# A change to a kernel

A Trainium2 kernel in raw Bass. Each change is traced through the code before it is run; then its result is given, and at the end why.

## The inputs

From the reference program:

~~~python
kernel_name = 'mk_gnn_preln_d2_gnn_r32_e87aa8'
~~~

The reference program's inputs, by name, type and shape:

~~~text
x: float32 [3125, 96]
src: int32 [53125]
dst: int32 [53125]
edge_attr_32: float32 [53125, 32]
L0_gnn_W: float32 [96, 96]
L0_gnn_B: float32 [96, 96]
L1_gnn_We: float32 [32, 96]
L1_gnn_be: float32 [96]
L1_gnn_W1: float32 [96, 96]
L1_gnn_b1: float32 [96]
L1_gnn_W2: float32 [96, 96]
L1_gnn_b2: float32 [96]
L1_gnn_gamma: float32 [96]
L1_gnn_beta: float32 [96]
~~~

## The kernel

This version passes the check below. Parts that the changes do not touch are left out, as marked.

~~~python
import concourse.bass as bass
from concourse import mybir
from contextlib import ExitStack
N_NODES = 3125
FEAT = 96
EDGE_FEAT = 32
N_EDGES = 53125
TILE = 128
TILES_PER_GROUP = 8
GROUP = TILE * TILES_PER_GROUP
N_GROUPS = -(-N_EDGES // GROUP)
N_TILES = N_GROUPS * TILES_PER_GROUP
# ... lines 13 to 15 left out
SLOTS = 4
ROUNDS = N_GROUPS // SLOTS
WINDOW = 80
N_WINDOWS = -(-N_NODES // WINDOW)
DENSE_K = SLOTS - 1
SRC_BUFFERS = 4
# ... lines 22 to 27 stand in the diff
assert N_GROUPS % EDGE_SLOTS == 0
PARTS = 125
PART_SPANS = ((0, 112), (112, PARTS))
BLOCKS = N_NODES // PARTS
ROW = FEAT + 1
BANK = 512
CHUNK_BOUNDS = (0, 5, 10, 15, 20, 22, BLOCKS)
CHUNK_COMPLETE = (3, 6, 9, 12, 12, ROUNDS)
CHUNKS = [range(b0, b1) for b0, b1 in zip(CHUNK_BOUNDS, CHUNK_BOUNDS[1:])]
N_CHUNKS = len(CHUNKS)
STARTS = [0] + sorted(set(CHUNK_COMPLETE[:-1]))
SPANS = [(r0, r1, [c for c in range(N_CHUNKS) if CHUNK_COMPLETE[c] == r0])
         for r0, r1 in zip(STARTS, STARTS[1:] + [ROUNDS])]
SELF_TERMS = ((0,), (1,), (2,), (3, 4), (5,))
SELF_SECOND = [chunks[1] for chunks in SELF_TERMS if len(chunks) > 1]
DVE_BLOCKS = 1
EPS = 1e-5
assert N_GROUPS == SLOTS * ROUNDS and BLOCKS * PARTS == N_NODES and LAST_TILE == N_TILES - 1
assert max(len(blocks) for blocks in CHUNKS) * ROW <= BANK
# ... lines 47 to 52 stand in the diff
    blocks = CHUNKS[c]
    middle = blocks.start + (len(blocks) + 1) // 2
    return range(middle, blocks.stop) if half else range(blocks.start, middle)
def gnn_two_layers(nc, x, src, dst, dst_grouped, edge_attr, w_neigh, w_self, w_edge, b_edge,
# ... lines 57 to 63 left out
    AX = mybir.AxisListType.X
# ... lines 65 to 68 left out
    with ExitStack() as ctx:
        def sb(name, shape, dt=fp32):
            return ctx.enter_context(nc.sbuf_tensor(name, shape, dt))
        def sem(name):
            return ctx.enter_context(nc.semaphore(name))
        x_sb = sb("x_sb", [PARTS, BLOCKS, FEAT])
        h1_parts = sb("h1_parts", [PARTS, BLOCKS, 3, FEAT], bf16)
        x_mid = sb("x_mid", [PARTS, BLOCKS, FEAT])
# ... lines 77 to 81 left out
        degree = sb("degree", [PARTS, BLOCKS])
        hT = sb("hT", [FEAT, N_NODES])
# ... lines 84 to 86 left out
        h2T = h2T_space[0:FEAT]
        h_rest = h2T_space[0:PARTS, 0:BLOCKS * FEAT].rearrange("p (b f) -> p b f", f=FEAT)
        sums = [sb(f"sums{layer}", [ROW, N_NODES + WINDOW]) for layer in range(2)]
# ... lines 90 to 109 left out
        message = sb("message", [TILE, TILES_PER_GROUP, FEAT])
        edges = sb("edges", [EDGE_FEAT + 1, EDGE_SLOTS, GROUP])
# ... lines 112 to 116 left out
        pull_onehot = src_onehot[0:PARTS].rearrange("p t n -> p (t n)")[:, 0:2 * BLOCKS * TILE].rearrange(
            "p (i b e) -> p i b e", i=2, b=BLOCKS)
# ... lines 119 to 125 left out
        w_neigh_sb = sb("w_neigh_sb", [ROW, ROW])
        w_self_sb = sb("w_self_sb", [FEAT, FEAT])
        w_edge_wide = sb("w_edge_wide", [EDGE_FEAT + 1, 3 * FEAT])
# ... lines 129 to 132 left out
        bn_parts = sb("bn_parts", [FEAT, 2 * N_CHUNKS, 6])
# ... lines 134 to 138 left out
        psum = ctx.enter_context(nc.psum_tensor("psum", [TILE, 8, BANK], fp32))
        window_ps = [psum[:, 0, first:first + WINDOW] for first in (0, 2 * TILE, 3 * TILE)]
# ... lines 141 to 145 left out
        pulled_ps = [psum[:, bank + 1, pulled_cols].rearrange("p (i f) -> p i f", i=3) for bank in (1, 3)]
        assert pulled_cols.stop <= BANK
        def node_ps(bank, c, width):
            bank = psum[0:PARTS, bank, :]
            return bank[:, 0:len(CHUNKS[c]) * width].rearrange("p (b f) -> p b f", f=width)
        def half_columns(c, half):
            blocks = half_blocks(c, half)
            return slice(blocks.start * PARTS, blocks.stop * PARTS)
        def half_ps(bank, c, half):
            return psum[0:FEAT, bank, 0:len(half_blocks(c, half)) * PARTS]
# ... lines 156 to 164 left out
        SUMS_BANK, RESULT_BANK = 4, 2
        mm1_banks, mm2_banks = (5, 6), (7, 5)
        def place(layer, k):
            return k if layer == 0 else k % 2
        def self_bank(c):
            return 5 if c in SELF_SECOND else 6
        def transposed_ps(layer, c, half):
            if layer == 1:
                return half_ps((3, 5, 6, 7)[(2 * c + half) % 4], c, half)
            if c in SELF_SECOND:
                first = half * len(half_blocks(c, 0)) * PARTS
                return psum[0:FEAT, 5, first:first + len(half_blocks(c, half)) * PARTS]
            return half_ps(5 + half, c, half)
        x_loaded = [sem(f"x_loaded{c}") for c in range(N_CHUNKS)]
        src_loaded = sem("src_loaded")
        dst_loaded = sem("dst_loaded")
        grp_loaded = sem("grp_loaded")
# ... lines 182 to 188 stand in the diff
        gathered = [[sem(f"gathered{layer}_{k}") for k in range(SLOTS)] for layer in range(2)]
        constants_loaded = sem("constants_loaded")
        eps_made = sem("eps_made")
        consts_made = sem("consts_made")
# ... lines 193 to 200 left out
        table_written = [sem(f"table_written{layer}") for layer in range(2)]
        transposed = sem("transposed")
        hT_copied = sem("hT_copied")
# ... lines 204 to 210 left out
        scattered = [sem(f"scattered{layer}") for layer in range(2)]
# ... lines 212 to 219 left out
        window_added = sem("window_added")
        dense_done = sem("dense_done")
        part_made = sem("part_made")
# ... lines 223 to 227 left out
        sums_done = sem("sums_done")
        neigh_done = sem("neigh_done")
        node_sums_read = sem("node_sums_read")
# ... lines 231 to 233 left out
        hT_summed = sem("hT_summed")
        mm1_done = sem("mm1_done")
        r1_ready = sem("r1_ready")
        mm2_done = sem("mm2_done")
        h2_ready = sem("h2_ready")
# ... lines 239 to 245 left out
        b1_col, b2_col, gamma_col, beta_col = (vectors[:, i:i + 1] for i in range(4))
# ... lines 247 to 249 left out
        def _(sp):
# ... lines 251 to 266 left out
            with sp.Fori(1, N_GROUPS // EDGE_SLOTS) as n:
                for k in range(EDGE_SLOTS):
                    sp.wait_ge(edge_terms, (n - 1) * EDGE_SLOTS + k + 1)
# ... lines 270 to 272 left out
            for c in range(N_CHUNKS):
                sp.wait_ge(out_ready, c + 1)
                for p0, p1 in PART_SPANS:
                    sp.dma_start(node_major(out)[p0:p1, chunk_blocks(c)],
                                 x_mid[p0:p1, chunk_blocks(c)]).then_inc(out_written, 16)
# ... lines 278 to 280 left out
        def _(pool):
            nc.gpsimd.memset(gate_in[:], 0).then_inc(gate_passed, 1)
            pool.wait_ge(gate_passed, 1)
            nc.gpsimd.memset(edges[EDGE_FEAT:, :, :], 1.0).then_inc(sums_cleared, 1)
            for layer in range(2):
                pool.wait_ge(sums_cleared, layer + 1)
                nc.gpsimd.memset(sums[layer][:], 0.0).then_inc(sums_cleared, 1)
            def gather_group(layer, r, k, tiles=TILES_PER_GROUP):
                if k % 2 == 0:
                    pool.wait_ge(gate_passed, (layer * N_GROUPS + r * SLOTS + k) // 2 + 1)
                    pool.wait_ge(slot_ready, layer * N_GROUPS + r * SLOTS + k + 2)
                    nc.gpsimd.tensor_tensor(gate_out[:], gate_in[:], gate_in[:],
                                            ALU.add).then_inc(gate_passed, 1)
                for j in range(tiles):
                    nc.gpsimd.indirect_dma_start(
                        out=rows[:, k, j, 0:FEAT], out_offset=None, in_=tables[layer],
                        in_offset=bass.IndirectOffsetOnAxis(ap=slot_idx[:, k, j:j + 1], axis=0),
                    ).then_inc(gathered[layer][k], 16)
            pool.wait_ge(table_written[0], 32 * N_CHUNKS)
# ... lines 300 to 308 left out
            with pool.Else():
                with pool.Fori(1, ROUNDS) as r:
                    for k in range(DENSE_K):
                        gather_group(0, r, k)
            pool.wait_ge(table_written[1], 32 * N_CHUNKS)
            with pool.If(odd):
                with pool.Fori(0, ROUNDS) as r:
# ... lines 316 to 324 stand in the diff
            def chained(instruction):
                steps[0] += 1
                instruction.then_inc(dve_step, 1)
                dve.wait_ge(dve_step, steps[0])
            def statistics(features, c):
                blocks = CHUNKS[c]
                for b in blocks:
                    last = nc.vector.bn_stats(block_stats[:, b], features[:, b])
                chained(last)
                for b in blocks:
                    last = nc.vector.bn_aggr(mean_var[:, b], block_stats[:, b])
                last.then_inc(var_ready, 1)
            def normalise(features, c, layer):
                here = chunk_blocks(c)
                dve.wait_ge(std_ready, layer * N_CHUNKS + c + 1)
                chained(nc.vector.reciprocal(rstd[:, here], rstd[:, here]))
                nc.vector.scalar_tensor_tensor(neg_mean_rstd[:, here], mean_var[:, here, 0], -1.0, rstd[:, here],
                                               ALU.mult, ALU.mult).then_inc(std_inv, 1)
                own = CHUNKS[c][:DVE_BLOCKS]
                for b in own:
                    last = nc.vector.tensor_scalar(h[:, b], features[:, b], mean_var[:, b, 0:1], 0.0,
                                                   ALU.subtract, ALU.max)
                chained(last)
                for b in own:
                    last = nc.vector.tensor_scalar(h[:, b], h[:, b], rstd[:, b:b + 1], None, ALU.mult)
                last.then_inc(h_dve, 1)
# ... lines 351 to 358 left out
            nc.vector.drain().then_inc(src_onehot_free, SRC_BUFFERS)
            nc.vector.drain().then_inc(consts_made, 1)
# ... lines 361 to 369 left out
            nc.vector.tensor_copy(slot_idx[:].rearrange("p s t -> p (s t)"),
                                  src_idx[:, 0:SLOTS * TILES_PER_GROUP]).then_inc(slot_ready, SLOTS)
            chained(nc.vector.tensor_reduce(grp_max[:], grp_i[:], AX, ALU.max))
            dve.wait_ge(constants_loaded, 16)
            nc.vector.tensor_scalar(grp_diag[:], identity[0:N_GROUPS, 0:N_GROUPS], grp_min[:], None,
                                    ALU.mult).then_inc(diag_ready, 1)
# ... lines 376 to 378 left out
            nc.vector.tensor_tensor(grp_odd[:], grp_odd[:], grp_early[:], ALU.add).then_inc(diag_ready, 1)
# ... lines 380 to 392 left out
            nc.vector.drain().then_inc(routing_ready, 1)
# ... lines 394 to 404 left out
            for j in range(SRC_BUFFERS):
                tile = DENSE_K * TILES_PER_GROUP + j
                source_onehot(slice(tile, tile + 1), j)
            def add_self_terms(chunks):
                for c in chunks:
# ... lines 410 to 433 stand in the diff
                shape = [PARTS, BLOCKS, TILE]
                nc.vector.tensor_tensor(
                    pull_onehot[:, k % 2],
                    pulled_src[:, k, :].rearrange("p (o e) -> p o e", o=1).to_broadcast(shape),
                    own_nodes[0:PARTS].rearrange("p (b o) -> p b o", o=1).to_broadcast(shape),
                    ALU.is_equal).then_inc(pull_onehots, 1)
            def split_h1(i, c):
                here = chunk_blocks(c)
# ... lines 442 to 444 left out
            def add_window(layer, start, made):
                window = sums[layer][:, bass.ds(start, WINDOW)]
                return nc.vector.tensor_tensor(window, window, made[0:ROW], ALU.add)
            def dense_onehots(r, tiles):
                group = r * SLOTS + DENSE_K
# ... lines 450 to 452 left out
                for j in tiles:
                    dve.wait_ge(src_onehot_free, r * TILES_PER_GROUP + j + 1)
                    source_onehot(bass.ds(group * TILES_PER_GROUP + j, 1), j)
            def split_features(i):
                dve.wait_ge(part_made, i + 1)
                nc.vector.tensor_tensor(h_rest[:], (h, h_rest)[i][:], h_parts[i][:, :, 0:FEAT],
                                        ALU.subtract).then_inc(rest_made, 1)
            def dense_round(r, span=None):
                begins = span is not None
                first, last = begins and r == 0, begins and r == ROUNDS - 1
# ... lines 463 to 469 left out
                else:
                    dense_onehots(r, range(SRC_BUFFERS, TILES_PER_GROUP))
                    group_onehot(0, r, 0)
                    group_onehot(0, r, 1)
                    scatter_group(0, r - 1, DENSE_K - 1, general=False)
                    if begins:
                        complete_sums()
                scatter_group(0, r, 0, general=False, first=first)
# ... lines 478 to 487 stand in the diff
                dve.wait_ge(dense_done, r + 1)
                dve.wait_ge(window_added, r * SLOTS + 2)
                add_window(0, start, dense_ps).then_inc(window_added, 1)
                nc.vector.drain().then_inc(slot_ready, 1)
                for c in chunks:
# ... lines 493 to 497 left out
            def refill_slot(group, k):
                nc.vector.tensor_copy(
                    slot_idx[:, k, :],
                    src_idx[:, bass.ds((group + SLOTS) * TILES_PER_GROUP, TILES_PER_GROUP)]
                ).then_inc(slot_ready, 1)
            def group_onehot(layer, r, k):
                group_tiles = bass.ds((r * SLOTS + k) * TILES_PER_GROUP, TILES_PER_GROUP)
# ... lines 505 to 532 stand in the diff
                        nc.vector.tensor_tensor(
                            dst_pass[:], dst_f[:, group_tiles],
                            windows_f[:, bass.ds(w, 1)].to_broadcast([TILE, TILES_PER_GROUP]),
                            ALU.subtract).then_inc(pass_shifted, 1)
                        dve.wait_ge(pass_shifted, passes + 1)
# ... lines 538 to 577 stand in the diff
            def complete_sums():
                chained(nc.vector.drain())
                nc.vector.drain().then_inc(sums_done, 1)
            def run_layer(layer, general):
                if general:
                    if layer == 0:
                        add_self_terms(range(N_CHUNKS))
                    with dve.Fori(0, ROUNDS) as r:
                        for k in range(SLOTS):
                            scatter_group(layer, r, k, general=True)
                    if layer == 0:
# ... lines 589 to 595 stand in the diff
                        if r0 + 1 < r1:
                            with dve.Fori(r0 + 1, r1) as r:
# ... lines 598 to 604 stand in the diff
                        split_h1(i, N_CHUNKS - 1)
# ... lines 606 to 620 stand in the diff
                    run_layer(layer, general=True)
                after = steps[0]
                steps[0] = before
                with dve.Else():
                    run_layer(layer, general=False)
                assert steps[0] == after
            dve.wait_ge(h2_ready, 2 * N_CHUNKS)
            nc.vector.bn_aggr(bn[:], bn_parts[:].rearrange("f c s -> f (c s)")).then_inc(bn_var, 1)
# ... lines 629 to 633 left out
            for c in range(N_CHUNKS):
                dve.wait_ge(result_done, c + 1)
                nc.vector.tensor_tensor(x_mid[:, chunk_blocks(c)], x_mid[:, chunk_blocks(c)],
                                        node_ps(RESULT_BANK + c, c, FEAT), ALU.add).then_inc(out_ready, 1)
        @block.scalar
        def _(act):
# ... lines 640 to 642 left out
            act.dma_start(src_idx[:, N_TILES:], src[:, 0:SLOTS * TILES_PER_GROUP]).then_inc(src_loaded, 16)
            act.dma_start(dst_i[:], dst).then_inc(dst_loaded, 16)
            def deviations(layer, c):
                act.wait_ge(var_ready, layer * N_CHUNKS + c + 1)
                nc.scalar.activation(rstd[:, chunk_blocks(c)], mean_var[:, chunk_blocks(c), 1], ACT.Sqrt,
                                     bias=eps_col[0:PARTS]).then_inc(std_ready, 1)
            def normalise(features, layer, c):
                act.wait_ge(std_inv, layer * N_CHUNKS + c + 1)
                for b in CHUNKS[c][DVE_BLOCKS:]:
                    last = nc.scalar.activation(h[:, b], features[:, b], ACT.Relu, bias=neg_mean_rstd[:, b:b + 1],
                                                scale=rstd[:, b:b + 1])
                last.then_inc(h_act, 1)
            def copy_transposed(layer, chunks):
                for c in chunks:
                    for half in range(2):
                        halves = 2 if layer == 0 and c in SELF_SECOND else half + 1
                        act.wait_ge(transposed, 2 * (layer * N_CHUNKS + c) + halves)
                        nc.scalar.copy(hT[:, half_columns(c, half)],
                                       transposed_ps(layer, c, half)).then_inc(hT_copied, 1)
# ... lines 662 to 688 left out
            def h1_round(i, c):
# ... lines 690 to 695 left out
                nc.scalar.copy(h1_parts[:, here, i], (h if i == 0 else h_rest)[:, here]).then_inc(h1_part[i], 1)
# ... lines 697 to 702 left out
            with act.Else():
                for k in range(SLOTS):
                    act.dma_start(pulled_src[:, k, :],
                                  pulled_sources[k:k + 1].to_broadcast([PARTS, TILE])
                                  ).then_inc(pulled_src_loaded[k], 16)
# ... lines 708 to 729 left out
            def relu_messages(group):
                for half in range(2):
                    tiles = slice(MESSAGE_TILES[half].start, MESSAGE_TILES[half].stop)
                    act.wait_ge(summed, 2 * group + half + 1)
                    nc.scalar.activation(message[:, tiles], message[:, tiles], ACT.Relu).then_inc(message_ready, 1)
            def load_pulled_sources(r, k):
# ... lines 736 to 741 stand in the diff
                    nc.scalar.activation(r1T[:, half_columns(c, half)], half_ps(mm1_banks[half], c, half), ACT.Relu,
                                         bias=b1_col).then_inc(r1_ready, 1)
            act.wait_ge(weights_loaded, 16 * N_WEIGHTS)
            with act.If(odd):
                with act.Fori(0, N_GROUPS) as group:
                    relu_messages(group)
                for c in range(N_CHUNKS):
# ... lines 749 to 765 stand in the diff
            act.wait_ge(bn_ready, 1)
            act.wait_ge(mm2_done, 2 * N_CHUNKS)
            for c in range(N_CHUNKS):
                here = chunk_nodes(c)
                nc.scalar.activation(r1T[:, here], h2T[:, here], ACT.Relu, bias=bn_shift[:],
                                     scale=bn_scale[:]).then_inc(resultT_ready, 1)
        @block.tensor
        def _(pe):
            def transpose_h(layer, c):
                pe.wait_ge(h_dve, layer * N_CHUNKS + c + 1)
                pe.wait_ge(h_act, layer * N_CHUNKS + c + 1)
                for half in range(2):
                    if layer == 1 and c >= 2:
                        pe.wait_ge(hT_copied, 2 * (N_CHUNKS + c - 2) + half + 1)
                    place = transposed_ps(layer, c, half)
                    for j, b in enumerate(half_blocks(c, half)):
                        last = nc.tensor.transpose(place[:, j * PARTS:(j + 1) * PARTS], h[:, b, :],
                                                   identity[0:PARTS, 0:PARTS])
                    last.then_inc(transposed, 1)
# ... lines 785 to 789 left out
            def transpose_for_self(c):
                if c in SELF_SECOND:
                    pe.wait_ge(hT_copied, 2 * c)
# ... lines 793 to 795 left out
            def self_term(c):
                pe.wait_ge(weights_loaded, 16 * N_WEIGHTS)
                pe.wait_ge(hT_copied, 2 * (c + 1))
                for j, b in enumerate(CHUNKS[c]):
                    last = nc.tensor.matmul(node_ps(self_bank(c), c, FEAT)[:, j, :],
                                            hT[:, b * PARTS:(b + 1) * PARTS], w_self_sb[:],
                                            start=True, stop=True)
                last.then_inc(self_done, 1)
            def scatter(width, lhs, here, counter, later):
                for j in range(TILES_PER_GROUP):
                    if j in later:
                        pe.wait_ge(*later[j])
# ... lines 808 to 827 stand in the diff
                last.then_inc(edge_terms, 1)
            def scatter_group(layer, r, k, general, first=False):
                group = r * SLOTS + k
                if layer == 0:
                    lhs, lhs_there = (lambda j: rows[:, k, j, :]), (gathered[0][k], (r + 1) * 16 * TILES_PER_GROUP)
# ... lines 833 to 839 stand in the diff
                if not general:
                    pe.wait_ge(*lhs_there)
                    pe.wait_ge(onehot_ready[layer], (r * DENSE_K + k if layer == 0 else group) + 1)
                    if layer == 0 and not first:
                        pe.wait_ge(window_added, r * SLOTS + k)
                    scatter(width, lhs, place(layer, k), scattered[layer], later)
                else:
                    with pe.Fori(0, N_WINDOWS) as w:
# ... lines 848 to 874 stand in the diff
                    pe.wait_ge(src_onehot_ready, r * TILES_PER_GROUP + j + 1)
                    for first in range(0, N_NODES, BANK):
                        here = slice(first, min(first + BANK, N_NODES))
                        last = nc.tensor.matmul(counts_ps[:, here], dst_onehot[:, j, :],
                                                src_onehot[:, j % SRC_BUFFERS, here],
                                                start=(j == 0), stop=(j == TILES_PER_GROUP - 1))
                    last.then_inc(src_onehot_free, 1)
                nc.tensor.drain().then_inc(counted, 1)
            def transpose_counts(r):
                pe.wait_ge(identity_copied, 1)
                pe.wait_ge(counts_copied, r + 1)
                for n, (b0, b1_) in enumerate(countsT_chunks):
                    for b in range(b0, b1_):
                        last = nc.tensor.transpose(countsT_ps(n)[:, b - b0, :],
                                                   counts[:, b * PARTS:(b + 1) * PARTS], identity_h[:])
                last.then_inc(countsT_done, 1)
            def multiply_counts(r):
                pe.wait_ge(part_made, 3)
                pe.wait_ge(countsT_copied, r + 1)
                for b in range(BLOCKS):
                    for i, part in enumerate(h_parts):
                        last = nc.tensor.matmul(dense_ps, part[:, b, :], countsT[:, b, :],
                                                start=(b == 0 and i == 0), stop=(b == BLOCKS - 1 and i == 2))
                last.then_inc(dense_done, 1)
            def dense_round(r, span=None):
                own, complete_chunks = ((), ()) if span is None else (SELF_TERMS[span], SPANS[span][2])
                first = span == 0
                count_edges(r)
                if not first:
                    scatter_group(0, r - 1, DENSE_K - 1, general=False)
                scatter_group(0, r, 0, general=False, first=first)
                transpose_counts(r)
# ... lines 907 to 916 stand in the diff
                    self_term(c)
                multiply_counts(r)
                for c in own[1:]:
# ... lines 920 to 922 left out
            for layer in range(2):
                if layer == 1:
                    for c in range(N_CHUNKS):
                        transpose_h(1, c)
                    pe.wait_ge(hT_copied, 4 * N_CHUNKS)
                with pe.If(odd):
                    if layer == 0:
                        for c in range(N_CHUNKS):
                            transpose_for_self(c)
                            self_term(c)
                    with pe.Fori(0, ROUNDS) as r:
# ... lines 934 to 944 stand in the diff
                            if r0 + 1 < r1:
# ... lines 946 to 966 stand in the diff
                    last = nc.tensor.transpose(node_ps(RESULT_BANK + c, c, FEAT)[:, j, :],
                                               r1T[:, b * PARTS:(b + 1) * PARTS],
                                               identity[0:FEAT, 0:FEAT])
                last.then_inc(result_done, 1)
# ... lines 971 to 1013 left out
~~~

## The check

Each version is built for the chip and then run in the instruction-level simulator with its race detector on. The run must end, and the outputs must be finite and agree with the reference within bounds. A version can fail by a data race, a semaphore race, a deadlock, NaN or inf, wrong values, a read of memory that it has not written, or a refusal by the build. The simulator fills memory that was never written with NaN and refuses most reads of bytes that still belong to an earlier tile. The race detector takes semaphore waits and drains, with what follows from them, as order. Queue order serves between TensorE's matmuls and transposes, except in the row-tile case below; on another engine it does not order a compute instruction's write after an earlier compute instruction's read, whatever the distance. It also counts as data races, when nothing orders them, two engines on one PSUM bank and 32-partition quadrant, reads included; two matmuls from different row tiles of one tiling mode into one bank and quadrant; and two Pool instructions in which different Q7 cores both read or both write the same 16 partitions, the cores being counted from each operand's start partition. A wait on an engine's compute instruction covers its earlier compute instructions. Most reads of SBUF or PSUM bytes last written under another tensor's name are refused, padding included.

## Change 1, to the kernel above

~~~diff
--- before.py
+++ after.py
@@ -22,6 +22,7 @@
 SRC_PITCH = N_NODES + N_NODES % 2
 SRC_SHIFT = N_NODES // 2
 assert GROUP <= 2048 and SRC_SHIFT < 2048 and N_NODES - SRC_SHIFT < 2048
+LAST_PULLED = 0
 PULLED = TILES_PER_GROUP - 1
 EDGE_SLOTS = 2
 MESSAGE_TILES = (range(0, 5), range(5, TILES_PER_GROUP))
@@ -47,6 +48,12 @@
 CONSTANT_WIDTHS = (TILE, WINDOW, N_WINDOWS, 1, BLOCKS)
 def chunk_blocks(c):
     return slice(CHUNKS[c].start, CHUNKS[c].stop)
+def is_pulled(k, last_round):
+    return not last_round or k <= LAST_PULLED
+def next_group(r, k, ahead):
+    return (r, k + ahead) if k + ahead < SLOTS else (r + 1, k + ahead - SLOTS)
+def mlp_stages(chunks, k):
+    return [(c, stage) for i, c in enumerate(chunks) for stage in range(2) if 2 * i + stage == k]
 def chunk_nodes(c):
     return slice(CHUNKS[c].start * PARTS, CHUNKS[c].stop * PARTS)
 def half_blocks(c, half):
@@ -182,7 +189,6 @@
         weights_loaded = sem("weights_loaded")
         edges_loaded = [sem(f"edges_loaded{k}") for k in range(EDGE_SLOTS)]
         pulled_src_loaded = [sem(f"pulled_src_loaded{k}") for k in range(SLOTS)]
-        pulled_summed = sem("pulled_summed")
         pull_onehots = sem("pull_onehots")
         h1_part = [sem(f"h1_part{i}") for i in range(3)]
         h1_rest = [sem(f"h1_rest{i}") for i in range(2)]
@@ -316,9 +322,11 @@
                     for k in range(SLOTS):
                         gather_group(1, r, k)
             with pool.Else():
-                with pool.Fori(0, ROUNDS) as r:
+                with pool.Fori(0, ROUNDS - 1) as r:
                     for k in range(SLOTS):
                         gather_group(1, r, k, PULLED)
+                for k in range(SLOTS):
+                    gather_group(1, ROUNDS - 1, k, PULLED if is_pulled(k, True) else TILES_PER_GROUP)
         @block.vector
         def _(dve):
             steps = [0]
@@ -410,24 +418,20 @@
                     dve.wait_ge(self_done, c + 1)
                     nc.vector.tensor_tensor(x_mid[:, chunk_blocks(c)], x_sb[:, chunk_blocks(c)],
                                             node_ps(self_bank(c), c, FEAT), ALU.add).then_inc(self_added, 1)
-            def add_edge_terms(group, k, r, general):
-                tiles = TILES_PER_GROUP if general else PULLED
-                dve.wait_ge(gathered[1][k], (r + 1) * 16 * tiles)
+            def add_edge_terms(r, k, pulled, general):
+                group = r * SLOTS + k
+                tiles = PULLED if pulled else TILES_PER_GROUP
+                rows_before = r * 16 * (TILES_PER_GROUP if general else PULLED)
+                dve.wait_ge(gathered[1][k], rows_before + 16 * tiles)
                 dve.wait_ge(edge_terms, group + 1)
                 parity = 0 if general else k % 2
                 for half in range(2):
                     here = slice(MESSAGE_TILES[half].start, min(MESSAGE_TILES[half].stop, tiles))
                     added = nc.vector.tensor_tensor(message[:, here], rows[:, k, here, 0:FEAT],
                                                     edge_ps[parity][half][:, 0:here.stop - here.start], ALU.add)
-                    if half == 1 and not general:
-                        parts = pulled_ps[parity]
-                        nc.vector.tensor_copy(message[:, PULLED], parts[:, 1]).then_inc(pulled_summed, 1)
-                        for i in (2, 0):
-                            dve.wait_ge(pulled_summed, 2 * group + (1 if i == 2 else 2))
-                            added = nc.vector.tensor_tensor(message[:, PULLED], message[:, PULLED],
-                                                            parts[:, i], ALU.add)
-                            if i == 2:
-                                added.then_inc(pulled_summed, 1)
+                    if half == 1 and pulled:
+                        added = nc.vector.tensor_reduce(message[:, PULLED],
+                                                        pulled_ps[parity].rearrange("e i f -> e f i"), AX, ALU.add)
                     added.then_inc(summed, 1)
             def make_pull_onehot(r, k):
                 dve.wait_ge(pulled_src_loaded[k], (r + 1) * 16)
@@ -478,10 +482,10 @@
                 group_onehot(0, r, 2)
                 chunks = SPANS[span][2] if begins else []
                 for c in chunks[:1]:
-                    finish_chunk(0, c, general=False)
+                    finish_chunk(c, general=False)
                 scatter_group(0, r, 1, general=False)
                 for c in chunks[1:]:
-                    finish_chunk(0, c, general=False)
+                    finish_chunk(c, general=False)
                 for c in chunks:
                     split_h1(0, c)
                 start = group_start(r * SLOTS + DENSE_K)
@@ -505,28 +509,31 @@
                 make_onehot(dst_rel[:, group_tiles], onehot[place(layer, k)]).then_inc(onehot_ready[layer], 1)
             def group_start(group):
                 return dve.value_load(starts_i[0:1, bass.ds(group, 1)], min_val=0, max_val=N_NODES - 1)
-            def scatter_group(layer, r, k, general, first=False, last=False):
+            def message_group(r, k, last_round=False, hidden=None):
+                group = r * SLOTS + k
+                start = group_start(group)
+                add_edge_terms(r, k, is_pulled(k, last_round), general=False)
+                refill_slot(group, k)
+                if not last_round:
+                    make_pull_onehot(*next_group(r, k, 2))
+                if hidden is not None:
+                    add_hidden(hidden)
+                if k < SLOTS - 1 or not last_round:
+                    group_onehot(1, *next_group(r, k, 1))
+                dve.wait_ge(scattered[1], group + 1)
+                add_window(1, start, window_ps[place(1, k)])
+            def scatter_group(layer, r, k, general, first=False):
                 group = r * SLOTS + k
                 group_tiles = bass.ds(group * TILES_PER_GROUP, TILES_PER_GROUP)
                 if not general:
                     start = group_start(group)
-                    if layer == 1:
-                        group_onehot(layer, r, k)
                 if layer == 1:
-                    add_edge_terms(group, k, r, general)
-                    if not general:
-                        refill_slot(group, k)
-                        if k < 2:
-                            make_pull_onehot(r, k + 2)
-                        elif not last:
-                            make_pull_onehot(r + 1, k - 2)
+                    add_edge_terms(r, k, pulled=False, general=True)
                 if not general:
-                    dve.wait_ge(scattered[layer], (r * DENSE_K + k if layer == 0 else group) + 1)
-                    if layer == 0 and not first:
+                    dve.wait_ge(scattered[0], r * DENSE_K + k + 1)
+                    if not first:
                         dve.wait_ge(window_added, r * SLOTS + (3 if k == 2 else k))
-                    added = add_window(layer, start, window_ps[place(layer, k)])
-                    if layer == 0:
-                        added.then_inc(window_added, 1)
+                    add_window(0, start, window_ps[place(0, k)]).then_inc(window_added, 1)
                 else:
                     with dve.Fori(0, N_WINDOWS) as w:
                         passes = (layer * N_GROUPS + group) * N_WINDOWS + w
@@ -538,40 +545,38 @@
                         make_onehot(dst_pass[:], onehot[0]).then_inc(pass_onehot, 1)
                         dve.wait_ge(pass_scattered, passes + 1)
                         add_window(layer, w * WINDOW, window_ps[0])
-                if layer == 0 or general:
-                    refill_slot(group, k)
-            def finish_chunk(layer, c, general):
-                if layer == 1:
-                    chained(nc.vector.drain())
-                if layer == 0:
-                    here = chunk_blocks(c)
-                    sums_ps = node_ps(SUMS_BANK, c, ROW)
-                    dve.wait_ge(neigh_done, c + 1)
-                    chained(nc.vector.tensor_scalar(degree[:, here], sums_ps[:, :, FEAT], 1.0, None, ALU.max))
-                    chained(nc.vector.reciprocal(degree[:, here], degree[:, here]))
-                    for i, b in enumerate(CHUNKS[c]):
-                        last = nc.vector.scalar_tensor_tensor(
-                            x_mid[:, b], sums_ps[:, i, 0:FEAT], degree[:, b:b + 1],
-                            x_mid[:, b], ALU.mult, ALU.add)
-                    chained(last)
-                    nc.vector.drain().then_inc(node_sums_read, 1)
-                    statistics(x_mid, c)
-                    if c == 0:
-                        dve.wait_ge(table_written[0], 32 * N_CHUNKS)
-                        if not general:
-                            dve.wait_ge(part_made, 3)
-                    dve.wait_ge(transposed, 2 * (c + 1))
-                    normalise(x_mid, c, 1)
-                else:
-                    dve.wait_ge(hT_copied, 4 * N_CHUNKS)
-                    here = chunk_nodes(c)
-                    nc.vector.tensor_tensor(hT[:, here], hT[:, here], sums[1][0:FEAT, here],
-                                            ALU.add).then_inc(hT_summed, 1)
-                    for half in range(2):
-                        dve.wait_ge(mm2_done, 2 * c + half + 1)
-                        cols = h2T[:, half_columns(c, half)]
-                        chained(nc.vector.tensor_scalar(cols, half_ps(mm2_banks[half], c, half), b2_col, None, ALU.add))
-                        nc.vector.bn_stats(bn_parts[:, 2 * c + half, :], cols).then_inc(h2_ready, 1)
+                refill_slot(group, k)
+            def finish_chunk(c, general):
+                here = chunk_blocks(c)
+                sums_ps = node_ps(SUMS_BANK, c, ROW)
+                dve.wait_ge(neigh_done, c + 1)
+                chained(nc.vector.tensor_scalar(degree[:, here], sums_ps[:, :, FEAT], 1.0, None, ALU.max))
+                chained(nc.vector.reciprocal(degree[:, here], degree[:, here]))
+                for i, b in enumerate(CHUNKS[c]):
+                    last = nc.vector.scalar_tensor_tensor(
+                        x_mid[:, b], sums_ps[:, i, 0:FEAT], degree[:, b:b + 1],
+                        x_mid[:, b], ALU.mult, ALU.add)
+                chained(last)
+                nc.vector.drain().then_inc(node_sums_read, 1)
+                statistics(x_mid, c)
+                if c == 0:
+                    dve.wait_ge(table_written[0], 32 * N_CHUNKS)
+                    if not general:
+                        dve.wait_ge(part_made, 3)
+                dve.wait_ge(transposed, 2 * (c + 1))
+                normalise(x_mid, c, 1)
+            def add_aggregate(c):
+                chained(nc.vector.drain())
+                dve.wait_ge(hT_copied, 4 * N_CHUNKS)
+                here = chunk_nodes(c)
+                nc.vector.tensor_tensor(hT[:, here], hT[:, here], sums[1][0:FEAT, here],
+                                        ALU.add).then_inc(hT_summed, 1)
+            def add_hidden(c):
+                for half in range(2):
+                    dve.wait_ge(mm2_done, 2 * c + half + 1)
+                    cols = h2T[:, half_columns(c, half)]
+                    chained(nc.vector.tensor_scalar(cols, half_ps(mm2_banks[half], c, half), b2_col, None, ALU.add))
+                    nc.vector.bn_stats(bn_parts[:, 2 * c + half, :], cols).then_inc(h2_ready, 1)
             odd = dve.value_load(odd_i[0:1, 0:1], min_val=0, max_val=2 * N_GROUPS)
             dve.wait_ge(weights_loaded, 16 * N_WEIGHTS)
             dve.wait_ge(sums_cleared, 3)
@@ -589,7 +594,11 @@
                         for _ in SPANS:
                             complete_sums()
                     for c in range(N_CHUNKS):
-                        finish_chunk(layer, c, general)
+                        if layer == 0:
+                            finish_chunk(c, general)
+                        else:
+                            add_aggregate(c)
+                            add_hidden(c)
                 elif layer == 0:
                     for span, (r0, r1, chunks) in enumerate(SPANS):
                         dense_round(r0, span)
@@ -598,7 +607,8 @@
                                 dense_round(r)
                     scatter_group(0, ROUNDS - 1, DENSE_K - 1, general=False)
                     complete_sums()
-                    finish_chunk(0, N_CHUNKS - 1, general)
+                    finish_chunk(N_CHUNKS - 1, general)
+                    group_onehot(1, 0, 0)
                     for k in range(2):
                         make_pull_onehot(0, k)
                     for i in range(2):
@@ -606,15 +616,18 @@
                 else:
                     for r0, r1, chunks in SPANS:
                         for c in chunks:
-                            finish_chunk(layer, c, general)
+                            add_aggregate(c)
+                        for k in range(SLOTS):
+                            hidden = [c for c, stage in mlp_stages(chunks, k - 1) if stage == 1]
+                            message_group(r0, k, r0 == ROUNDS - 1, *hidden)
                         if r0 + 1 < r1:
-                            with dve.Fori(r0, r1) as r:
+                            with dve.Fori(r0 + 1, r1) as r:
                                 for k in range(SLOTS):
-                                    scatter_group(layer, r, k, general=False)
-                        else:
-                            for k in range(SLOTS):
-                                scatter_group(layer, r0, k, general=False, last=True)
-                    finish_chunk(layer, N_CHUNKS - 1, general)
+                                    message_group(r, k)
+                    for c, stage in mlp_stages(chunks, SLOTS - 1):
+                        add_hidden(c)
+                    add_aggregate(N_CHUNKS - 1)
+                    add_hidden(N_CHUNKS - 1)
             for layer in range(2):
                 before = steps[0]
                 with dve.If(odd):
@@ -736,6 +749,11 @@
                 act.dma_start(pulled_src[:, k, :],
                               pulled_sources[bass.ds(r * SLOTS + k, 1)].to_broadcast([PARTS, TILE])
                               ).then_inc(pulled_src_loaded[k], 16)
+            def relu_and_load(r, k, last_round=False):
+                relu_messages(r * SLOTS + k)
+                if not last_round:
+                    act.wait_ge(pull_onehots, r * SLOTS + k + 1)
+                    load_pulled_sources(r + 1, k)
             def hidden_layer(c):
                 for half in range(2):
                     act.wait_ge(mm1_done, 2 * c + half + 1)
@@ -749,17 +767,15 @@
                     hidden_layer(c)
             with act.Else():
                 for r0, r1, chunks in SPANS:
-                    for c in chunks:
-                        hidden_layer(c)
+                    for k in range(SLOTS):
+                        relu_and_load(r0, k, r0 == ROUNDS - 1)
+                        for c, stage in mlp_stages(chunks, k):
+                            if stage == 0:
+                                hidden_layer(c)
                     if r0 + 1 < r1:
-                        with act.Fori(r0, r1) as r:
+                        with act.Fori(r0 + 1, r1) as r:
                             for k in range(SLOTS):
-                                relu_messages(r * SLOTS + k)
-                                act.wait_ge(pull_onehots, r * SLOTS + k + 1)
-                                load_pulled_sources(r + 1, k)
-                    else:
-                        for k in range(SLOTS):
-                            relu_messages(r0 * SLOTS + k)
+                                relu_and_load(r, k)
                 hidden_layer(N_CHUNKS - 1)
             act.wait_ge(bn_var, 1)
             nc.scalar.activation(bn_scale[:], bn[:, 1:2], ACT.Sqrt, bias=eps_col[0:FEAT]).then_inc(bn_std, 1)
@@ -808,20 +824,20 @@
                     last = nc.tensor.matmul(window_ps[here][0:width], lhs(j), onehot[here][:, j, :],
                                             start=(j == 0), stop=(j == TILES_PER_GROUP - 1))
                 last.then_inc(counter, 1)
-            def edge_products(r, k, general):
+            def edge_products(r, k, pulled, general):
                 pe.wait_ge(edges_loaded[k % EDGE_SLOTS], (r * (SLOTS // EDGE_SLOTS) + k // EDGE_SLOTS + 1) * 16)
                 parity = 0 if general else k % 2
-                if not general:
+                if pulled:
                     pe.wait_ge(pull_onehots, r * SLOTS + k + 1)
-                    pulled = pulled_ps[parity].rearrange("e i f -> e (i f)")
-                    nc.tensor.matmul(pulled, edges[:, k % EDGE_SLOTS, PULLED * TILE:], w_edge_wide[:],
+                    pulled_rows = pulled_ps[parity].rearrange("e i f -> e (i f)")
+                    nc.tensor.matmul(pulled_rows, edges[:, k % EDGE_SLOTS, PULLED * TILE:], w_edge_wide[:],
                                      start=True, stop=False)
                     for b in range(BLOCKS):
-                        nc.tensor.matmul(pulled, pull_onehot[:, k % 2, b, :],
+                        nc.tensor.matmul(pulled_rows, pull_onehot[:, k % 2, b, :],
                                          h1_parts[:, b].rearrange("s i f -> s (i f)"),
                                          start=False, stop=(b == BLOCKS - 1))
                 for half, tiles in enumerate(MESSAGE_TILES):
-                    for j in tiles if general or half == 0 else tiles[:-1]:
+                    for j in tiles if not pulled or half == 0 else tiles[:-1]:
                         last = nc.tensor.matmul(edge_ps[parity][half][:, j - tiles.start],
                                                 edges[:, k % EDGE_SLOTS, j * TILE:(j + 1) * TILE],
                                                 w_edge_sb, start=True, stop=True)
@@ -833,7 +849,7 @@
                     later = {}
                 else:
                     if general:
-                        edge_products(r, k, general)
+                        edge_products(r, k, pulled=False, general=True)
                     lhs, lhs_there = (lambda j: message[:, j, :]), (message_ready, 2 * group + 1)
                     later = {MESSAGE_TILES[1].start: (message_ready, 2 * group + 2)}
                 width = ROW if layer == 0 else FEAT
@@ -848,27 +864,33 @@
                         pe.wait_ge(*lhs_there)
                         pe.wait_ge(pass_onehot, (layer * N_GROUPS + group) * N_WINDOWS + w + 1)
                         scatter(width, lhs, 0, pass_scattered, later)
-            def finish_chunk(layer, c):
-                if layer == 0:
-                    pe.wait_ge(sums_done, [r1 for _, r1, _ in SPANS].index(CHUNK_COMPLETE[c]) + 1)
-                    if c > 0:
-                        pe.wait_ge(node_sums_read, c)
-                    for j, b in enumerate(CHUNKS[c]):
-                        last = nc.tensor.matmul(node_ps(SUMS_BANK, c, ROW)[:, j, :],
-                                                sums[0][:, b * PARTS:(b + 1) * PARTS],
-                                                w_neigh_sb[:], start=True, stop=True)
-                    last.then_inc(neigh_done, 1)
-                else:
+            def finish_chunk(c):
+                pe.wait_ge(sums_done, [r1 for _, r1, _ in SPANS].index(CHUNK_COMPLETE[c]) + 1)
+                if c > 0:
+                    pe.wait_ge(node_sums_read, c)
+                for j, b in enumerate(CHUNKS[c]):
+                    last = nc.tensor.matmul(node_ps(SUMS_BANK, c, ROW)[:, j, :],
+                                            sums[0][:, b * PARTS:(b + 1) * PARTS],
+                                            w_neigh_sb[:], start=True, stop=True)
+                last.then_inc(neigh_done, 1)
+            def mlp_stage(c, stage):
+                if stage == 0:
                     pe.wait_ge(hT_summed, c + 1)
                     if c > 0:
                         pe.wait_ge(h2_ready, 2 * c)
                     for half in range(2):
                         nc.tensor.matmul(half_ps(mm1_banks[half], c, half), w1_sb[:], hT[:, half_columns(c, half)],
                                          start=True, stop=True).then_inc(mm1_done, 1)
+                else:
                     for half in range(2):
                         pe.wait_ge(r1_ready, 2 * c + half + 1)
                         nc.tensor.matmul(half_ps(mm2_banks[half], c, half), w2_sb[:], r1T[:, half_columns(c, half)],
                                          start=True, stop=True).then_inc(mm2_done, 1)
+            def message_group(r, k, last_round=False):
+                if k < SLOTS - 1 or not last_round:
+                    ahead = next_group(r, k, 1)
+                    edge_products(*ahead, is_pulled(ahead[1], last_round), general=False)
+                scatter_group(1, r, k, general=False)
             def count_edges(r):
                 pe.wait_ge(dst_onehot_ready, r + 1)
                 for j in range(TILES_PER_GROUP):
@@ -907,10 +929,10 @@
                 for c in own[:1]:
                     transpose_for_self(c)
                 for c in complete_chunks[:1]:
-                    finish_chunk(0, c)
+                    finish_chunk(c)
                 scatter_group(0, r, 1, general=False)
                 for c in complete_chunks[1:]:
-                    finish_chunk(0, c)
+                    finish_chunk(c)
                 for c in own[1:]:
                     transpose_for_self(c)
                 for c in own[:1]:
@@ -934,11 +956,15 @@
                         for k in range(SLOTS):
                             scatter_group(layer, r, k, general=True)
                     for c in range(N_CHUNKS):
-                        finish_chunk(layer, c)
+                        if layer == 0:
+                            finish_chunk(c)
+                        else:
+                            for stage in range(2):
+                                mlp_stage(c, stage)
                 with pe.Else():
                     if layer == 1:
                         pe.wait_ge(h1_part[2], N_CHUNKS)
-                        edge_products(0, 0, general=False)
+                        edge_products(0, 0, pulled=True, general=False)
                     for span, (r0, r1, chunks) in enumerate(SPANS):
                         if layer == 0:
                             dense_round(r0, span)
@@ -946,21 +972,20 @@
                                 with pe.Fori(r0 + 1, r1) as r:
                                     dense_round(r)
                         else:
-                            for c in chunks:
-                                finish_chunk(1, c)
+                            for k in range(SLOTS):
+                                message_group(r0, k, r0 == ROUNDS - 1)
+                                for c, stage in mlp_stages(chunks, k):
+                                    mlp_stage(c, stage)
                             if r0 + 1 < r1:
-                                with pe.Fori(r0, r1) as r:
+                                with pe.Fori(r0 + 1, r1) as r:
                                     for k in range(SLOTS):
-                                        edge_products(*((r, k + 1) if k + 1 < SLOTS else (r + 1, 0)), general=False)
-                                        scatter_group(1, r, k, general=False)
-                            else:
-                                for k in range(SLOTS):
-                                    if k + 1 < SLOTS:
-                                        edge_products(r0, k + 1, general=False)
-                                    scatter_group(1, r0, k, general=False)
+                                        message_group(r, k)
                     if layer == 0:
                         scatter_group(0, ROUNDS - 1, DENSE_K - 1, general=False)
-                    finish_chunk(layer, N_CHUNKS - 1)
+                        finish_chunk(N_CHUNKS - 1)
+                    else:
+                        for stage in range(2):
+                            mlp_stage(N_CHUNKS - 1, stage)
             for c in range(N_CHUNKS):
                 pe.wait_ge(resultT_ready, c + 1)
                 for j, b in enumerate(CHUNKS[c]):
~~~

### Trace

1. Hunks in order.
   - `LAST_PULLED`, `is_pulled`, `next_group` and `mlp_stages` are added, and the semaphore `pulled_summed` goes.
   - Pool peels layer 1's round 12, with 7 or 8 gathers into `rows[:, k]`.
   - `add_edge_terms` takes `pulled` and sums three PSUM parts with one `tensor_reduce`.
   - DVE gets `message_group`, with the onehot built one group ahead; `finish_chunk` splits into `add_aggregate` and `add_hidden`.
   - `group_onehot(1, 0, 0)` moves to the end of layer 0.
   - ACT gets `relu_and_load`, interleaved with `hidden_layer`.
   - PE gets `edge_products(..., pulled, ...)`, `mlp_stage` and `message_group`.
   - The first round of each span is peeled.

2. Constants. 53125/1024 gives N_GROUPS = 52 and ROUNDS = 13. STARTS = [0,3,6,9,12]. SPANS = (0,3,[]), (3,6,[0]), (6,9,[1]), (9,12,[2]), (12,13,[3,4]). With chunks [0], `mlp_stages` gives k=0 (0,0) and k=1 (0,1). With [3,4] it gives (3,0), (3,1), (4,0), (4,1) at k=0..3.

3. Do the gather counts agree? Pool issues 7 gathers per slot for rounds 0..11. In round 12 it issues 7 for k=0 and 8 for k=1..3. DVE waits `r*16*7 + 16*tiles`. At r=12, k=0 that is 1344+112 = 1456 = 13*112. At k=1 it is 1344+128 = 1472, exactly what Pool posts. In general mode the wait is r*128+128, as issued. The counts close.

4. Do PE and DVE agree on which groups are pulled? Group (12,0) comes from PE's `message_group(11, 3)` with last_round False, so pulled. DVE's `is_pulled(0, True)` is 0<=0, True. For k=1..3 both give False. The 8-tile path reads `edge_ps[parity][1][:, 0:3]`, and PE writes j-5 = 0,1,2. The views' definition is left out; general mode uses three tiles at parity 0, and parity 1's view is not shown.

5. Does tile 7 in `edge_ps` trample `pulled_ps`? Three parts take 288 columns and must end by 512, so they may overlap columns 192..288. PE writes group g+1 in `message_group(g)`, after `scatter(g-1)` in its queue. That scatter waited for both halves of `message_ready` of g-1, which follow `summed`, on the reduce. Hence DVE's bank reads of g-1 are done. For (12,1) this covers (11,3). The waits close it.

6. Is the reduce legal and complete? The input view "e i f -> e f i" is [128,96,3], one PSUM input. The output `message[:, PULLED]` is [128,96] fp32. Summing over innermost i gives the same three terms in another fp32 order. `pulled_summed` only chained read-modify-writes that no longer exist. `added` is now the reduce, so its `summed` increment also covers the preceding add of tiles 5 and 6.

7. Onehot ahead. Count: one at the end of layer 0 plus 51 (skipped at k=3 of round 12) is 52, as PE's `onehot_ready[1] >= group+1` needs. Can `group_onehot(g+1)` overwrite a buffer in use? It writes parity (g+1)%2, last read by `scatter(g-1)`. DVE waited `scattered[1] >= g` in message_group(g-1). For g=0 the target is `onehot[1]`, read in layer 0 by scatter (12,1), whose completion DVE waited for; `onehot[0]` likewise for (12,0).

8. Bank 0 holds both window areas. Can PE's scatter(g+1) write while DVE's `add_window(g)` reads? The earlier onehot no longer gives this order. PE's first matmul still waits `message_ready >= 2(g+1)+1`, which follows ACT's relu, which follows DVE's `summed(g+1)`, issued after `add_window(g)`. The wait covers earlier DVE instructions. The same chain orders overlapping `sums[1]` windows between add_window(g) and (g+1), because the latter waits `scattered`.

9. Pull onehots. Two at start, then one for each of groups 0..47, total 50: the last serve (12,0) and (12,1). PE's greatest wait is 49 for (12,0). ACT's greatest is 11*4+3+1 = 48. Group (12,1)'s is made and not used. Overwriting parity g%2 follows `edge_terms >= g+1`, so PE's reads of g are over. Loads into `pulled_src` for (12,2) and (12,3) are issued but nobody waits for them; no printed later access touches them.

10. Slots. `refill_slot` stays after the `rows` reads, and `slot_ready` keeps its order. General mode still refills at the end of each scatter in both layers. The last gathers need index column 7, which the refill copies whole; general mode also gathers that tile.

11. Hang test in span (3,6,[0]). DVE adds aggregate 0 (`hT_summed`=1), then message_group(3,0). PE scatters (3,0), then mm1 for chunk 0 needs 1 and `h2_ready` 0. ACT relus (3,0), then reads mm1. PE scatters (3,1), whose relu follows that hidden layer on ACT, then mm2. DVE in k=2 first takes edge terms of (3,2), which PE issued in k=1, then waits `mm2_done` 1 and 2. Its next pull onehot and load have been served. No cycle.

12. Last span. mlp(3,0) at k=0, (3,1) at k=1. At k=2 PE needs `h2_ready >= 8`, given by DVE's add_hidden(3) inside k=2, before DVE waits for anything later. PE's scatter(12,2) needs onehot (12,2), built in DVE's k=1. mlp(4,1) follows scatter(12,3), and DVE's trailing `mlp_stages(chunks, 3)` is add_hidden(4). Chunk 5 follows on all three engines with `hT_summed` 6 and `h2_ready` 10. No deadlock.

13. MLP banks 5, 6, 7 against bank 0 and edge banks 1..4: disjoint. mm2 half 1 in bank 5 waits for `r1_ready` of half 1, after ACT read bank 5. The next mm1 waits `h2_ready >= 2c`, after DVE's chained reads. `h2T` shares space with `h_rest`; PE waited `h1_part[2]` before its first edge product, and DVE follows `edge_terms`. Layer 1's transposes end at `hT_copied` 4*6.

14. `assert steps[0] == after`. Layer 1 general: 6*1 + 6*2 = 18 chained steps. The other branch: aggregates 0..5 give 6, hidden 0,1,2 in spans, 3 at k=2, then 4 and 5 give 12; 18. Layer 0's count is untouched. `*hidden` never holds more than one chunk.

15. Forecast. No fault was found. The riskiest new access is the scatter into bank 0 with the onehot already built; the `message_ready` wait, resting on `summed` behind `add_window`, closes it. What remains is unseen: parity 1's view of `edge_ps` and register use in the peeled rounds. The version should pass.

Verdict before the run: it passes the check (chance of passing: 86 in 100).

### Result

The version failed with a semaphore race.

~~~text
SemaphoreRace: The program ends on core 0 but no engine of the core is ordered after these semaphore increments. Wait for each on core 0 before the program ends (a plain Pool drain also waits for Pool's own DMAs):
  semaphore $114 pulled_src_loaded2: Activation (I-5627) (incremented it to 208)
  semaphore $115 pulled_src_loaded3: Activation (I-5647) (incremented it to 208)
~~~

## Trying a fix

Step 9 found it: the loads for groups (12,2) and (12,3) are the last increments to 208 of `pulled_src_loaded2` and `pulled_src_loaded3`. Only the removed `make_pull_onehot` calls waited for them. ACT, which issues them, can wait after its loop without a further peel of round 11.

~~~diff
--- before.py
+++ after.py
@@ -777,4 +777,6 @@
                             for k in range(SLOTS):
                                 relu_and_load(r, k)
+                for k in range(2, SLOTS):
+                    act.wait_ge(pulled_src_loaded[k], 16 * ROUNDS)
                 hidden_layer(N_CHUNKS - 1)
             act.wait_ge(bn_var, 1)
~~~

Each slot gets one load at the start and twelve in rounds 0 to 11, so 13 * 16 = 208 is reached and the wait can end. DVE's wait for 192 comes before the last load, through `pull_onehots`. Slots 0 and 1 are already waited for at 208. The loads depend on nothing behind the new waits, so no cycle forms. A fault in values or elsewhere that this message hid is the remaining risk. Chance of passing: 90 in 100.

The patched version passed the check.

The run confirms that waiting for the two final loads clears the race and that the check finds no second fault behind it; the patched version was not run on a chip. The patch cures the fault: each wait counts its slot's full total. It gives up nothing of the change except that ACT's last `hidden_layer` now follows those loads. Their data stay unused, so peeling round 11 on ACT and skipping both loads there would be another mend.

## Why change 1 failed

The rule comes from the message: an engine must be ordered after each of these DMA increments before the program ends. Before the change, `if k < 2:` with `make_pull_onehot(r, k + 2)` also ran in the last round and gave that order.

By the Trainium skill's DMA page the full count means that the data has landed, so the wait is real completion order. On a chip (not run) no printed line reads those bytes afterwards, and a whole round and the output stores follow, so harm is unlikely.

The trace in hindsight. Step 9 reached the exact place and closed it wrongly: "Loads into `pulled_src` for (12,2) and (12,3) are issued but nobody waits for them; no printed later access touches them." The quoted sentence is true; the conclusion that the loads are harmless to the check was wrong. The step saw that nobody waits, but tested only for a conflicting access to the data and never asked whether the semaphore's last increment must be ordered before the program ends.

The printed code gave the answer: 13 loads in each of four slots make 52, against 50 pull onehots. The diff also changed ACT and DVE unequally: ACT's round 11 still loads all four slots, while DVE's round 12 makes no pull onehot.

Step 15 then ranked the bank 0 scatter as the riskiest access and dropped this finding, so its "No fault was found" and "The version should pass" were wrong. The other counts hold on recounting: 1456 and 1472 for the gathers, 52 group onehots, 18 chained steps.

To carry over. When a change removes the last consumer of a DMA'd buffer, compare each completion semaphore's final value with the greatest wait on it, slot by slot. Even for a load whose data nobody needs, this check wants some engine ordered after its completion before the program ends, for example by a wait for the full count or, for Pool's own DMAs, by a plain Pool drain.
